# Two stacked attention layers with normalised input, null key and residual

A Trainium2 kernel in Tile, and a series of changes to it. Each change is traced through the code, then its result is given.

For each of two layers the kernel handles every batch as a chain of small steps: load, normalise, transpose, project, attend, output projection and store. Layer 0 reads `x` and writes the DRAM tile `mid`, and layer 1 reads `mid` and writes `out`. Most products are TensorE matmuls on high and low `F32R` parts, softmax runs on ScalarE, VectorE and GpSimd, and 32x32 VectorE transposes are completed by a trip through DRAM tiles named `turned`. The first 64 queries see 64 keys and the last 64 see 128, so each logits tile holds three 64-key blocks between two null columns. The steps are entered in `plan` with times and issued under `tc.manual_schedule`, while Tile supplies the semaphores and hands out the slots of each tag.

## The inputs

The reference program's inputs, by name, type and shape:

~~~text
x: float32 [64, 128, 512]
fside_16xSxS_0: float32 [16, 128, 128]
cond_64: float32 [64, 64]
mask_BxS_bk0: bool [64, 128]
mask_BxS_bf1: bool [64, 128]
L0_cond_g_in: float32 [512]
L0_cond_null_attn_bias: float32 [16]
L0_cond_Wq: float32 [512, 1024]
L0_cond_Wkv: float32 [512, 128]
L0_cond_Wo: float32 [1024, 512]
L0_cond_g_out: float32 [512]
L1_cond_g_norm: float32 [512]
L1_cond_Wq: float32 [512, 1024]
L1_cond_Wkv: float32 [512, 128]
L1_cond_q_scale: float32 [64]
L1_cond_k_scale: float32 [64]
L1_cond_null_attn_bias: float32 [16]
L1_cond_w0: float32 [1, 512]
L1_cond_b0: float32 [512]
L1_cond_g0: float32 [512]
L1_cond_w1: float32 [512, 512]
L1_cond_b1: float32 [512]
L1_cond_g1: float32 [512]
L1_cond_w2: float32 [512, 16]
L1_cond_b2: float32 [16]
L1_cond_Wout: float32 [1024, 512]
L1_cond_g_out: float32 [512]
~~~

## The kernel

This version passes the check below. Parts that the changes do not touch are left out, as marked.

~~~python
from contextlib import ExitStack
import concourse.bass as bass
import concourse.tile as tile
from concourse import mybir
from concourse.masks import make_identity
from concourse._compat import with_exitstack
F32 = mybir.dt.float32
F32R = mybir.dt.float32r
I32 = mybir.dt.int32
U8 = mybir.dt.uint8
AF = mybir.ActivationFunctionType
ALU = mybir.AluOpType
AX = mybir.AxisListType
PSUM = bass.MemoryType.PSUM
P = 128
S = 128
DIM = 512
H = 16
DH = 64
NC = DIM // P
NP = H // 2
NQ = H * DH
WC = 18 * DH
BANKS = (
# ... lines 25 to 27 left out
KEYC = (16 * DH, 0)
VALC = (17 * DH, DH)
QHEADS = (((14, 16),), ((0, 4), (4, 8), (8, 12), (12, 16)))
QCOLS = (((0, 16, 0),), ((0, 16, 2 * DH),))
HQ = S // 2
KC = 3 * HQ
KN = KC + 2
NT = 4
SQ = 32
NS = S // SQ
SCALED = (1, 3)
MB = 2
EPS = 1e-5
NEG = -1e38
BIG = 3e38
NORM2_MIN = 1e-24
ENGINES = {
# ... lines 45 to 50 left out
def tile_two_attention_layers(ctx: ExitStack, tc: tile.TileContext, a, out: bass.AP):
    nc = tc.nc
    x = a["x"]
    B = x.shape[0]
    def pool(name, bufs, **kw):
        return ctx.enter_context(tc.tile_pool(name=name, bufs=bufs, **kw))
    const = pool("const", 1)
    def cons(shape, name, dt=F32):
        return const.tile(shape, dt, tag=name, name=name)
# ... lines 60 to 70 left out
    mid = pdr.tile([B, S, DIM], F32, tag="mid", name="mid")
    bias1 = pdr.tile([P, 4, 2, KN], F32, tag="bias1", name="bias1")
    ident = cons([P, P], "ident")
    neghalf = cons([P, 7], "neghalf")
    NB = 2
# ... lines 76 to 91 left out
    def pow_neghalf(t, n):
        nc.gpsimd.tensor_tensor(t, t, neghalf[:, 0:n], ALU.pow)
    def ln_stats(src, root=True):
        st = p4.tile([P, 6], F32, tag="st", name="st")
        nc.vector.bn_stats(st, src)
        mv = p4.tile([P, 2], F32, tag="mv", name="mv")
        nc.vector.bn_aggr(mv, st)
        rs = p4.tile([P, 1], F32, tag="rs", name="rs")
        if root:
            ln_root((mv, rs))
        return mv, rs
    def ln_root(stats):
        mv, rs = stats[0:2]
        nc.gpsimd.tensor_scalar_add(rs, mv[:, 1:2], EPS)
        pow_neghalf(rs, 1)
    def split_lo(lo, src, hi):
        nc.vector.tensor_tensor(lo, src, hi.bitcast(F32), ALU.subtract)
    def in_both(t, row):
        for m in range(2):
            nc.sync.dma_start(out=t[m * DH : (m + 1) * DH, :], in_=row[:, None])
    def null_bias(L):
        t = p1.tile([P, 4, 2], F32, tag=f"nbias{L}", name="nbias")
# ... lines 114 to 120 left out
    def null_halves(L, col):
        hi, lo = nulls[L]
        nc.vector.tensor_copy(hi, col)
        split_lo(lo, col, hi)
    def prep_layer(L, w, raws):
        g_in, Wq, Wkv = (a[n] for n in names[L][0:3])
        def first():
            w["gin"] = p1.tile([P, NC], F32, tag=f"gin{L}", name="gin")
            with nc.allow_non_contiguous_dma(reason="512 gains, once"):
                nc.sync.dma_start(out=w["gin"], in_=g_in.rearrange("(c p) -> p c", p=P))
            w["wh"] = wts.tile([P, NC, WC], F32R, tag=f"wh{L}", name="wh")
            w["wl"] = wts.tile([P, NC, WC], F32R, tag=f"wl{L}", name="wl")
        def load(c):
            cs = slice(c * P, (c + 1) * P)
            raw = w["raw", c] = raws(c)
            for h0, nh, n0 in QCOLS[L]:
                nc.sync.dma_start(
                    out=raw[:, n0 : n0 + nh * DH], in_=Wq[cs, h0 * DH : (h0 + nh) * DH]
                )
            nk_ = 1 if VALC[L] == KEYC[L] + DH else 2
            for n0, k0 in ((KEYC[L], 0), (VALC[L], DH))[0:nk_]:
                width = 2 * DH // nk_
                nc.sync.dma_start(out=raw[:, n0 : n0 + width], in_=Wkv[cs, k0 : k0 + width])
        def high(c, n0=0, n1=WC):
            nc.scalar.activation(
                w["wh"][:, c, n0:n1], w["raw", c][:, n0:n1], AF.Copy,
                scale=w["gin"][:, c : c + 1],
            )
        def low(c, n0=0, n1=WC):
            nc.vector.scalar_tensor_tensor(
                w["wl"][:, c, n0:n1], w["raw", c][:, n0:n1], w["gin"][:, c : c + 1],
                w["wh"][:, c, n0:n1].bitcast(F32), ALU.mult, ALU.subtract,
            )
        return first, load, high, low
    def prep_out(L, w, raws, held):
        Wo = a[names[L][3]].rearrange("(c p) m -> p c m", p=P)
        tags = ("woh", "wol") if L == 0 else ("wh0", "wl0")
        def first():
            for k, part in enumerate(("woh", "wol")):
                w[part] = wts.tile([P, NP, DIM], F32R, tag=tags[k], name=part)
        def load(m):
            w["rawo", m] = raws(m)
            nc.sync.dma_start(out=w["rawo", m], in_=Wo[:, held * m : held * m + held, :])
        def part(hp):
            return w["rawo", hp // held][:, hp % held, :]
        def high(hp):
            if "woh" not in w:
                first()
            nc.scalar.copy(w["woh"][:, hp, :], part(hp))
        def low(hp):
            split_lo(w["wol"][:, hp, :], part(hp), w["woh"][:, hp, :])
        def gain():
            w["gout"] = p1.tile([P, DIM], F32, tag="gout", name="gout")
            nc.sync.dma_start(out=w["gout"], in_=a[names[L][4]].partition_broadcast(P))
# ... lines 175 to 177 left out
    def by_column(t):
        return t.rearrange("p (c k b) -> p c b k", b=2, k=SQ)
    def columns(t):
        return t.rearrange("p (c b k) -> p c b k", b=2, k=SQ)
    def causal():
        both = p1.tile([P, KC + S], F32, tag="yn", name="causal")
# ... lines 184 to 194 left out
    def load_bias0(g):
        raw = p1.tile([P, 2, KC], F32, tag=f"o{'hl'[g % 2]}{g // 2}", name="rawb")
# ... lines 197 to 205 left out
    def place_null(out, nb):
        nc.scalar.copy(out[:, :, 0 :: KN - 1], nb[:, :, None].to_broadcast([P, 2, 2]))
    def bias0(raw, hidden, nb, out):
        nc.gpsimd.tensor_tensor(
            raw, raw, hidden[:, None, :].to_broadcast([P, 2, KC]), ALU.add
        )
        for t in range(2):
            nc.scalar.copy(columns(out[:, t, 1 : KC + 1]), by_column(raw[:, t, :]))
        place_null(out, nb)
    def prep_bias1():
        d = {}
        def rows():
            big = wts.tile([P, 7, DIM], F32, tag="wh1", name="rows")
# ... lines 219 to 224 left out
            d["w1"] = wts.tile([P, NC, DIM], F32, tag="wl1", name="w1")
# ... lines 226 to 244 left out
        def null_norm():
            nn = d["nn"] = cons([P, 1], "nn")
            nc.vector.scalar_tensor_tensor(ks2, ks2, 8.0, d["ksc"], ALU.mult, ALU.mult)
            sq = p2.tile([P, DH], F32, tag="sq", name="sq")
            nc.vector.tensor_tensor(sq, nk, nk, ALU.mult)
            nc.vector.tensor_reduce(nn, sq, AX.X, ALU.add)
        def null_root():
            nc.gpsimd.tensor_scalar_max(d["nn"], d["nn"], NORM2_MIN)
            pow_neghalf(d["nn"], 1)
        def null_key():
            col = d["nn"]
            nc.vector.scalar_tensor_tensor(
                col, col, d["q_scale"], d["k_scale"], ALU.mult, ALU.mult
            )
            nc.vector.scalar_tensor_tensor(col, col, 8.0, nkcol, ALU.mult, ALU.mult)
            null_halves(1, col)
        def position():
            posi = d["posi"] = p4.tile([P, 1], I32, tag="posi", name="posi")
            nc.gpsimd.iota(posi, [[0, 1]], base=0, channel_multiplier=1)
        def first():
            d["h"] = p1.tile([P, 2, DIM], F32, tag="work", name="h0")
            h = d["h"][:, 0, :]
            pos = p4.tile([P, 1], F32, tag="pos", name="pos")
            nc.vector.tensor_copy(pos, d["posi"])
            nc.vector.scalar_tensor_tensor(h, d["w0"], pos, d["b0"], ALU.mult, ALU.add)
            d["stats"] = ln_stats(h, root=False)
        def second():
            ps = d["ps"] = ps_tr.tile([P, DIM], F32, tag="tr", name="ps_h1")
            for c in range(NC):
                nc.tensor.matmul(
                    ps, d["hT", 0][:, c, :], d["w1"][:, c, :],
                    start=(c == 0), stop=(c == NC - 1),
                )
        def third():
            d["h"] = p1.tile([P, 2, DIM], F32, tag="work", name="h1")
            h = d["h"][:, 0, :]
            nc.vector.tensor_tensor(h, d["ps"], d["b1"], ALU.add)
            d["stats"] = ln_stats(h, root=False)
        def root():
            ln_root(d["stats"])
        def half(n):
            mv, rs = d["stats"]
            h = d["h"][:, 0, :]
            nc.vector.scalar_tensor_tensor(
                h, h, mv[:, 0:1], d[f"g{n}"], ALU.subtract, ALU.mult
            )
            nc.vector.tensor_scalar(h, h, rs, 0.5, ALU.mult, ALU.mult)
        def tanh():
            nc.scalar.activation(d["h"][:, 1, :], d["h"][:, 0, :], AF.Tanh)
        def silu():
            h, th = (d["h"][:, k, :] for k in range(2))
            nc.vector.scalar_tensor_tensor(h, th, 1.0, h, ALU.add, ALU.mult)
        def turn():
            ps = d["ps"] = ps_tr.tile([P, NC, P], F32, tag="tr", name="ps_hT")
            for c in range(NC):
                nc.tensor.transpose(ps[:, c, :], d["h"][:, 0, c * P : (c + 1) * P], ident)
        def turned(n):
            nc.vector.tensor_copy(d["hT", n], d["ps"])
        def table():
            pst = d["ps"] = ps_tr.tile([H, P], F32, tag="tr", name="ps_table")
            for c in range(NC):
                nc.tensor.matmul(
                    pst, d["w2"][:, c, :], d["hT", 1][:, c, :],
                    start=(c == 0), stop=(c == NC - 1),
                )
        def rows_of_table():
            work = p1.tile([P, 2, DIM], F32, tag="work", name="table")
# ... lines 312 to 314 left out
            scratch = pdr.tile([2, 8, 2 * P], F32, tag="scratch", name="scratch")
# ... lines 316 to 318 left out
            d["raw"] = wts.tile([P, 4, 2, KC], F32, tag="wh1", name="raw_bias")
# ... lines 320 to 329 left out
            d["bias"] = wts.tile([P, 4, 2, KN], F32, tag="wl1", name="bias1")
        def in_order(g):
            for t in range(2):
                nc.scalar.copy(
                    columns(d["bias"][:, g, t, 1 : KC + 1]), by_column(d["raw"][:, g, t, ::-1])
                )
            place_null(d["bias"][:, g], d["nb"][:, g])
            nc.sync.dma_start(out=bias1[:, g], in_=d["bias"][:, g])
# ... lines 338 to 350 left out
    def mask_rows(L, b):
        g = b // MB
        if (L, g) not in mu8s:
            mu8 = mu8s[L, g] = p2.tile([P, MB, KC], U8, tag="mu8", name="mu8")
            rows = masks[L][g * MB : (g + 1) * MB]
            nc.sync.dma_start(out=mu8[:, :, HQ:KC], in_=rows.partition_broadcast(P))
            nc.sync.dma_start(out=mu8[:, :, 0:HQ], in_=rows[:, 0:HQ].partition_broadcast(P))
# ... lines 358 to 368 left out
    class Duo:
        def __init__(self, d):
            self.d = d
            self.done = set()
            self.x, self.ps, self.q = {}, {}, {}
        def input(self, part, i):
            if part not in self.x:
                self.x[part] = p1.tile([P, NC, 2, P], F32R, tag=part, name=part)
            return self.x[part][:, :, i, :]
        def direct(self, n, k, chunks=None):
# ... lines 379 to 382 left out
            for i in steps:
                hp, i = divmod(i, 3 * NC)
                c, m = divmod(i, 3)
                if hp == 0 and i == 0:
# ... lines 387 to 389 left out
                    self.ps[n] = pool_.tile([P, 2 - n // 3, 2, P], F32, tag=tag, name="pqT")
# ... lines 391 to 397 left out
        def queries(self, n):
            if n not in self.q:
                self.q[n] = [
                    p1.tile([P, 2, 2, 2, HQ], F32R, tag=f"qT{part}{n}", name="qT")
                    for part in "hl"
                ]
            return self.q[n]
        def parts(self, n):
            for t in self.queries(n):
                yield t.rearrange("p b f m r -> p m (b f) r")[:, 0 : 2 - n // 3]
            yield self.ps[n].rearrange("p m b (f r) -> p m (b f) r", r=HQ)
        def direct_high(self, n):
            hi, _, src = self.parts(n)
            nc.scalar.copy(hi, src)
        def direct_low(self, n):
            hi, lo, src = self.parts(n)
            split_lo(lo, src, hi)
    class Batch:
        def __init__(self, L, b, t):
            self.L, self.b, self.t = L, b, t
            self.w = ws[L]
            self.src = (x if L == 0 else mid)[b]
            self.done = set()
            self.duo = duos[b // 2] if L == 0 else None
            self.ps, self.rn = {}, {}
            self.q, self.pt_q, self.rows = {}, {}, {}
            self.sim, self.s, self.tt, self.turned = {}, {}, {}, {}
            self.pT, self.av, self.oh, self.ol = {}, {}, {}, {}
        def load(self, tag=None):
            self.x = p2.tile([P, DIM], F32, tag=tag or "x", name="x")
            nc.sync.dma_start(out=self.x, in_=self.src)
            if not tag:
                self.load_mask()
        def load_mask(self):
            mask_rows(self.L, self.b)
        def reload(self):
            self.xr = p2.tile([P, DIM], F32, tag="xr", name="xr")
            nc.sync.dma_start(out=self.xr, in_=self.src)
        def stats(self):
            self.st_x = ln_stats(self.x, root=False)
        def root(self):
            ln_root(self.st_x)
            mv, rs = self.st_x
            self.shift = p4.tile([P, 1], F32, tag="shift", name="shift")
            nc.gpsimd.tensor_scalar(self.shift, mv[:, 0:1], rs, -1.0, ALU.mult, ALU.mult)
        def norm(self):
            xn = p2.tile([P, DIM], F32, tag="xn", name="xn")
            o, i = xn, self.x
            if self.t > 3:
                o = o.rearrange("p (c b k) -> p c b k", c=NC, b=NS)
                i = i.rearrange("p (c k b) -> p c b k", c=NC, b=NS)
            nc.scalar.activation(o, i, AF.Identity, bias=self.shift, scale=self.st_x[1])
            self.x = xn
        def turn_x(self):
            if self.t < 4:
                pt = ps_tr.tile([P, NC, P], F32, tag="tr", name="pt_x")
                for c in range(NC):
                    nc.tensor.transpose(pt[:, c, :], self.x[:, c * P : (c + 1) * P], ident)
                self.xT = pt.rearrange("p c (i q) -> p i c q", q=SQ)
                return
            tt = self.tt["x"] = p2.tile([P, NS, NC, SQ], F32, tag="tt", name="tt")
            nc.vector.transpose(
                tt.rearrange("p b c i -> p c b i"),
                self.x.rearrange("p (c b k) -> p c b k", c=NC, b=NS),
            )
        def send_x(self):
            if self.t > 3:
                self.turned["x"] = pdr.tile(
                    [NS, P, NC * SQ], F32, tag=f"turnedx{self.t % 2}", name="turned"
                )
                nc.sync.dma_start(
                    out=self.turned["x"].rearrange("i (k b) n -> (i k) b n", b=NS),
                    in_=self.tt["x"].rearrange("p b c i -> p b (c i)"),
                )
        def fetch_x(self):
            if self.t > 3:
                self.xT = p1.tile([P, NS, NC, SQ], F32, tag="xT", name="xT")
                nc.sync.dma_start(
                    out=self.xT.rearrange("p i c q -> p i (c q)"),
                    in_=self.turned["x"].rearrange("i p n -> p i n"),
                )
        def input(self, part):
            if self.duo:
                return self.duo.input(part, self.b % 2)
            return p1.tile([P, NC, P], F32R, tag=part, name=part)
        def norm_high(self):
            self.xh = self.input("xh")
            nc.scalar.copy(self.by_square(self.xh), self.xT)
        def norm_low(self):
            self.xl = self.input("xl")
            engine = nc.vector if self.t < 4 else nc.gpsimd
            engine.tensor_tensor(
                self.by_square(self.xl), self.xT, self.by_square(self.xh).bitcast(F32),
                ALU.subtract,
            )
        def project(self, n, k, steps=None, columns=None):
# ... lines 494 to 498 left out
            for i in steps or range(e * k, e * k + e):
                if n not in self.ps:
                    self.ps[n] = ps_q.tile([P, nn], F32, tag="q", name="pq")
# ... lines 502 to 507 left out
        def first_query(self, n):
            h0, h1 = QHEADS[self.L][n]
            return BANKS[self.L][n][1] - (h1 - h0) * DH if self.L else 0
        def take(self, n):
# ... lines 512 to 514 left out
            if self.L == 0:
                self.rows[n] = p1.tile([P, (h1 - h0) * DH], F32, tag="q0", name="q")
# ... lines 517 to 519 left out
            if n == 0:
                cols = [KEYC[1]] + cols
                self.rn = p4.tile([P, H + 1], F32, tag="rn", name="rn")
            rn = self.norms(n)
            for k, c in enumerate(cols):
                sq = p2.tile([P, DH], F32, tag="sq", name="sq")
# ... lines 526 to 528 left out
        def norms(self, n):
            h0, h1 = QHEADS[1][n]
            return self.rn[:, h0 + (n > 0) : h1 + 1]
        def power(self, n):
            rn = self.norms(n)
            nc.gpsimd.tensor_scalar_max(rn, rn, NORM2_MIN)
            pow_neghalf(rn, rn.shape[1])
        def part(self, columns, n, width):
            e = columns[self.L] - BANKS[self.L][n][0]
            return self.ps[n][:, e : e + width]
        def value(self):
            self.v = p4.tile([P, DH], F32, tag="v", name="v")
            nc.vector.tensor_tensor(self.v, self.part(VALC, 0, DH), nvrow, ALU.subtract)
        def early_value(self):
            self.ve = p4.tile([P, DH], F32, tag="ve", name="ve")
            nc.sync.dma_start(out=self.ve[HQ:S], in_=self.v[0:HQ])
        def key(self):
            self.mx, self.den = (
                p4.tile([P, 4, 2, 2], F32, tag=name, name=name) for name in ("mx", "den")
            )
            self.rd = p4.tile([P, 4, 2, 3], F32, tag="rd", name="rd")
            self.kd = p1.tile([P, 2, DH], F32, tag="kd", name="kd")
            k2 = self.part(KEYC, 0, DH)[:, None, :].to_broadcast([P, 2, DH])
            if self.L == 0:
                nc.vector.tensor_scalar_mul(self.kd, k2, DH**-0.5)
            else:
                nc.vector.scalar_tensor_tensor(
                    self.kd, k2, self.rn[:, 0:1],
                    ks2[:, None, :].to_broadcast([P, 2, DH]), ALU.mult, ALU.mult,
                )
        def scale(self, n):
# ... lines 560 to 563 left out
            self.rows[n] = p1.tile([P, nh * DH], F32, tag=("q0", "q1")[n % 2], name="q")
# ... lines 565 to 570 left out
        def key_T(self):
            self.pk = ps_tr.tile([P, P], F32, tag="tr", name="pt_k")
            nc.tensor.transpose(self.pk, self.kd.rearrange("p t d -> p (t d)"), ident)
        def key_parts(self, t):
            half = slice(t * DH, (t + 1) * DH)
            for k in (self.kh, self.kl):
                yield columns(k[half, t, 1 : S + 1])
            yield by_column(self.pk[half, :])
        def null_part(self, t, k):
            if self.b < NB:
# ... lines 581 to 584 left out
                )
        def key_high(self):
            self.kh, self.kl = kbh[self.t % NB], kbl[self.t % NB]
            for t in range(2):
                hi, _, src = self.key_parts(t)
                nc.scalar.copy(hi, src)
                self.null_part(t, 0)
        def key_low(self):
            for t in range(2):
                hi, lo, src = self.key_parts(t)
                split_lo(lo, src, hi)
                self.null_part(t, 1)
        def query_T(self, n):
            m = (QHEADS[self.L][n][1] - QHEADS[self.L][n][0]) // 2
            pt = self.pt_q[n] = ps_tr.tile([P, m, P], F32, tag="tr", name="pt_q")
            for k in range(m):
                nc.tensor.transpose(pt[:, k, :], self.rows[n][:, k * P : (k + 1) * P], ident)
        def query_parts(self, n):
# ... lines 603 to 607 left out
            if n not in self.q:
                part = "hl"[self.t % 2]
                self.q[n] = p1.tile([P, 2, 2, 2, HQ], F32R, tag=f"qT{part}{n}", name="qT")
# ... lines 611 to 613 left out
        def query_high(self, n):
            hi, _, src = self.query_parts(n)
            nc.scalar.copy(hi, src)
        def query_low(self, n):
            hi, lo, src = self.query_parts(n)
            split_lo(lo, src, hi)
        def mask(self):
            self.mrow = mask_row(self.L, self.b)
        def bias_mask(self, g):
            s = self.s[g] = ps.tile([P, 2, KN], F32, tag="s", name="s")
            nc.gpsimd.tensor_tensor(
                s, self.w["bias", g], self.mrow[:, None, :].to_broadcast([P, 2, KN]), ALU.add,
            )
        def query(self, g, f):
            for k in range(2):
                t = self.duo.q[g][k][:, self.b % 2, f] if self.L == 0 else self.q[g][:, k, f]
                yield t.rearrange("p m r -> p (m r)")
        def logits(self, g):
            sim = self.sim[g] = ps_sim.tile([P, 2 * (KN + 2)], F32, tag="sim", name="sim")
            for f in range(2):
                qh, ql = self.query(g, f)
                kh, kl = (k[:, :, 0 : HQ * (f + 1) + 2] for k in (self.kh, self.kl))
                o = self.of_half(sim, f)
                nc.tensor.matmul(o, qh, kh, start=True, stop=False)
                nc.tensor.matmul(o, qh, kl, start=False, stop=False)
                nc.tensor.matmul(o, ql, kh, start=False, stop=True)
        def of_half(self, sim, f):
            o = sim[:, 0 : 2 * (HQ + 2)] if f == 0 else sim[:, 2 * (HQ + 2) :]
            return o.rearrange("p (t k) -> p t k", t=2)
        def keys(self, f):
            return slice((HQ + 1) * f, HQ + 1 + f * (S + 1))
        def peak(self, g):
            for f in range(2):
                for t in range(2):
                    s = self.s[g][:, t, self.keys(f)]
                    nc.vector.tensor_tensor_reduce(
                        s, self.of_half(self.sim[g], f)[:, t, f : (HQ + 1) * (f + 1)], s, -1.0,
                        BIG, ALU.add, ALU.min, self.mx[:, g, t, f : f + 1],
                    )
        def exps(self, g):
            for f in range(2):
                for t in range(2):
                    s = self.s[g][:, t, self.keys(f)]
                    nc.scalar.activation(
                        s, s, AF.Exp, bias=self.mx[:, g, t, f : f + 1], scale=-1.0,
                        accum_out=self.den[:, g, t, f : f + 1],
                    )
        def recip(self, g):
            den, rd = self.den[:, g], self.rd[:, g]
            nc.vector.reciprocal(rd[:, :, 0:1], den[:, :, 0:1])
            nc.vector.reciprocal(rd[:, :, 1:3], den[:, :, 1:2].to_broadcast([P, 2, 2]))
        def by_scale(self, g):
            return self.L == 1 and g in SCALED
        def weigh_scaled(self, g):
            if self.by_scale(g):
                for f in range(2):
                    for t in range(2):
                        s = self.s[g][:, t, 1 + f * HQ : 1 + HQ + f * S]
                        nc.scalar.activation(s, s, AF.Copy, scale=self.rd[:, g, t, f : f + 1])
        def weigh(self, g):
            if not self.by_scale(g):
                s = self.s[g][:, :, 1 : KC + 1].rearrange("p t (c k) -> p t c k", k=HQ)
                nc.gpsimd.tensor_tensor(
                    s, s, self.rd[:, g, :, :, None].to_broadcast([P, 2, 3, HQ]), ALU.mult
                )
        def turn(self, g):
            h, e = divmod(g, 2)
            if h not in self.tt:
                self.tt[h] = p2.tile([P, 6, 2, 2, SQ], F32, tag="tt", name="tt")
            nc.vector.transpose(
                self.tt[h][:, :, e].rearrange("p b t i -> p t b i"),
                self.s[g][:, :, 1 : KC + 1].rearrange("p t (b k) -> p t b k", k=SQ),
            )
        def send(self, h):
            self.turned[h] = pdr.tile(
                [3, P, 2, 4 * SQ], F32, tag=f"turned{h}{self.t % 2}", name="turned"
            )
            nc.sync.dma_start(
                out=self.turned[h].rearrange("c p b n -> p c (b n)"),
                in_=self.tt[h].rearrange("p (c b) g t i -> p c (b g t i)", b=2),
            )
        def fetch(self, h):
            if not self.pT:
                self.pT["early"] = p1.tile([P, 4, 4 * SQ], F32, tag="pTe", name="pTe")
            self.pT[h] = p1.tile([P, 4, 4 * SQ], F32, tag=f"pT{h}", name="pT")
            early = self.pT["early"][h * HQ : (h + 1) * HQ]
            for c, to in ((0, early), (1, self.pT[h][0:HQ]), (2, self.pT[h][HQ:S])):
                nc.sync.dma_start(
                    out=to,
                    in_=self.turned[h][c].rearrange("(i k) b n -> (k b) i n", i=NS),
                )
        def product(self, h, f, v, w):
            for t in range(2):
                nc.tensor.matmul(
                    self.av[h][t * DH : (t + 1) * DH, :, f, :], v,
                    w.rearrange("p (m i) (g t q) -> p t g m i q", m=2, t=2, q=SQ)[:, t]
                    .rearrange("p g m i q -> p g (m i) q"),
                    start=True, stop=True,
                )
        def values(self, h):
            self.av[h] = ps_tr.tile([P, 4, 2, HQ], F32, tag="tr", name="av")
            self.product(h, 1, self.v, self.pT[h])
        def values_early(self):
            for h, v in enumerate((self.v, self.ve)):
                half = slice(h * HQ, (h + 1) * HQ)
                self.product(h, 0, v[half], self.pT["early"][half])
        def by_square(self, o):
            return o.rearrange("p c (i q) -> p i c q", q=SQ)
        def values_high(self, h):
            self.oh[h] = p1.tile([P, 4, 2, HQ], F32R, tag=f"oh{h}", name="oh")
            nc.scalar.activation(self.oh[h], self.av[h], AF.Identity, bias=nvcol)
        def values_low(self, h):
            self.ol[h] = p1.tile([P, 4, 2, HQ], F32R, tag=f"ol{h}", name="ol")
            nc.vector.scalar_tensor_tensor(
                self.ol[h], self.av[h], nvcol, self.oh[h].bitcast(F32), ALU.add, ALU.subtract
            )
        def output(self, c):
            w = self.w
            if c == 0:
                self.y = ps_y.tile([P, DIM], F32, tag="y", name="y")
# ... lines 734 to 741 left out
        def out_stats(self):
            self.st = ln_stats(self.y, root=False)
        def out_root(self):
            ln_root(self.st)
        def out_norm(self):
            self.yn = p1.tile([P, DIM], F32, tag="yn", name="yn")
            nc.vector.scalar_tensor_tensor(
                self.yn, self.y, self.st[0][:, 0:1], self.w["gout"], ALU.subtract, ALU.mult
            )
        def residual(self):
            nc.vector.scalar_tensor_tensor(
                self.xr, self.yn, self.st[1], self.xr, ALU.mult, ALU.add
            )
        def store(self):
            nc.sync.dma_start(out=(mid if self.L == 0 else out)[self.b], in_=self.xr)
    ws = ({}, {})
    duos = [Duo(d) for d in range(B // 2)]
    items = [[Batch(L, b, L * B + b) for b in range(B)] for L in range(2)]
    def do(item, step):
        if step not in item.done:
            item.done.add(step)
            name, *args = step
            getattr(item, name)(*args)
    def begin():
        w = ws[0]
        raw = wts.tile([P, NC, WC], F32, tag="wh1", name="raw")
        rawo = wts.tile([P, NP, DIM], F32, tag="wl1", name="rawo")
        first, load, high, low = prep_layer(0, w, lambda c: raw[:, c, :])
        outs = prep_out(0, w, lambda m: rawo[:, 4 * m : 4 * m + 4, :], 4)
        duo, pair, more = duos[0], items[0][0:2], items[0][2:4]
        def do_all(which, *steps):
            for step in steps:
                for b in which:
                    do(b, (step,))
        def load_x(which, tag):
            for b in which:
                b.load(tag)
                b.done.add(("load",))
# ... lines 780 to 799 left out
        sq = p2.tile([P, DH], F32, tag="sq", name="sq")
# ... lines 801 to 809 left out
        for c in range(NC):
            if c:
                high(c)
            low(c)
        def direct(n, *steps):
            duo.direct(n, None, [
                3 * NC * hp + 3 * c + m for hp in range(2 - n // 3) for c, m in steps
            ])
# ... lines 818 to 823 left out
        for n in range(NT):
            direct(n, *((c, m) for c in range(half, NC) for m in range(3)))
            for k in range(6 - 3 * (n // 3)):
                duo.done.add(("direct", n, k))
            do(duo, ("direct_high", n))
            do(duo, ("direct_low", n))
# ... lines 830 to 834 left out
        for b in pair:
            for k in range(3):
                do(b, ("project", 0, k))
            for step in ("key", "value", "early_value"):
                do(b, (step,))
            if b is pair[0]:
                do(b, ("take", 0))
                do(b, ("key_T",))
                do(b, ("key_high",))
                do(b, ("key_low",))
        do_all(more, "norm_high", "norm_low", "send_x", "fetch_x")
        do(pair[0], ("mask",))
        for g in range(4):
            w["bias", g] = wts.tile([P, 2, KN], F32, tag=f"bias{g}", name="bias0")
            bias0(rawb[g], hidden, nb[:, g], w["bias", g])
        return outs
    STEPS = (
        (
# ... lines 853 to 874 left out
            (3.74862, 0, ("project", 0, 1)), (3.75359, 0, ("project", 0, 2)),
            (3.75856, 0, ("take", 0)), (3.76354, 0, ("key",)), (3.77348, 0, ("value",)),
            (3.77845, 0, ("key_T",)), (3.78343, 0, ("key_high",)),
            (3.78348, 0, ("early_value",)), (3.78840, 0, ("key_low",)),
            (3.79337, 0, ("query_T", 0)), (3.79834, 0, ("query_high", 0)),
            (3.80331, 0, ("query_low", 0)), (3.80829, 0, ("bias_mask", 0)),
            (3.81326, 0, ("logits", 0)), (3.81823, 0, ("peak", 0)), (3.82320, 0, ("exps", 0)),
# ... lines 882 to 884 left out
            (3.86796, 0, ("weigh", 1)), (3.87293, 0, ("turn", 1)), (3.87790, 0, ("send", 0)),
            (3.88287, 0, ("fetch", 0)), (3.88785, 0, ("bias_mask", 2)),
            (3.89282, 0, ("logits", 2)), (3.89779, 0, ("peak", 2)), (3.90276, 0, ("exps", 2)),
            (3.90773, 0, ("recip", 2)), (3.91271, 0, ("weigh", 2)), (3.91768, 0, ("turn", 2)),
            (3.92265, 0, ("bias_mask", 3)), (3.92762, 0, ("logits", 3)),
            (3.93260, 0, ("peak", 3)), (3.93757, 0, ("exps", 3)), (3.94254, 0, ("recip", 3)),
            (3.94751, 0, ("weigh", 3)), (3.95249, 0, ("turn", 3)), (3.95746, 0, ("send", 1)),
            (3.96243, 0, ("fetch", 1)), (3.96740, 0, ("values", 0)),
            (3.97238, 0, ("values", 1)), (3.97735, 0, ("values_early",)),
            (3.98232, 0, ("values_high", 0)), (3.98729, 0, ("values_low", 0)),
            (3.99227, 0, ("values_high", 1)), (3.99724, 0, ("values_low", 1)),
            (4.00221, 0, ("output", 0)), (4.00718, 0, ("output", 1)),
            (4.01215, 0, ("output", 2)), (4.01713, 0, ("output", 3)),
# ... lines 898 to 902 left out
            (4.07680, 1, ("project", 0, 1)), (4.08177, 1, ("project", 0, 2)),
            (4.08674, 1, ("take", 0)), (4.09171, 1, ("key",)), (4.10166, 1, ("value",)),
            (4.10663, 1, ("key_T",)), (4.11160, 1, ("key_high",)),
            (4.11166, 1, ("early_value",)), (4.11657, 1, ("key_low",)),
            (4.12155, 1, ("query_T", 0)), (4.12652, 1, ("query_high", 0)),
            (4.13149, 1, ("query_low", 0)), (4.13646, 1, ("bias_mask", 0)),
            (4.14144, 1, ("logits", 0)), (4.14641, 1, ("peak", 0)), (4.15138, 1, ("exps", 0)),
# ... lines 910 to 912 left out
            (4.19613, 1, ("weigh", 1)), (4.20110, 1, ("turn", 1)), (4.20608, 1, ("send", 0)),
            (4.21105, 1, ("fetch", 0)), (4.21602, 1, ("bias_mask", 2)),
            (4.22099, 1, ("logits", 2)), (4.22597, 1, ("peak", 2)), (4.23094, 1, ("exps", 2)),
            (4.23591, 1, ("recip", 2)), (4.24088, 1, ("weigh", 2)), (4.24586, 1, ("turn", 2)),
            (4.25083, 1, ("bias_mask", 3)), (4.25580, 1, ("logits", 3)),
            (4.26077, 1, ("peak", 3)), (4.26575, 1, ("exps", 3)), (4.27072, 1, ("recip", 3)),
            (4.27569, 1, ("weigh", 3)), (4.28066, 1, ("turn", 3)), (4.28564, 1, ("send", 1)),
            (4.29061, 1, ("fetch", 1)), (4.29558, 1, ("values", 0)),
            (4.30055, 1, ("values", 1)), (4.30552, 1, ("values_early",)),
            (4.31050, 1, ("values_high", 0)), (4.31547, 1, ("values_low", 0)),
            (4.32044, 1, ("values_high", 1)), (4.32541, 1, ("values_low", 1)),
            (4.33039, 1, ("output", 0)), (4.33536, 1, ("output", 1)),
            (4.34033, 1, ("output", 2)), (4.34530, 1, ("output", 3)),
# ... lines 926 to 931 left out
        (
            (7.20000, ("load",)), (7.20818, ("stats",)), (7.21636, ("root",)),
            (7.22455, ("norm",)), (7.23273, ("turn_x",)), (7.24091, ("send_x",)),
            (7.24909, ("fetch_x",)), (7.25727, ("mask",)), (7.26545, ("norm_high",)),
            (7.27364, ("norm_low",)), (7.28182, ("project", 0, 0)),
            (7.29000, ("project", 0, 1)), (7.29818, ("project", 0, 2)), (7.30636, ("take", 0)),
            (7.32273, ("power", 0)), (7.33091, ("key",)), (7.33909, ("value",)),
            (7.34727, ("key_T",)), (7.34909, ("early_value",)), (7.35545, ("key_high",)),
            (7.36364, ("key_low",)), (7.37182, ("scale", 0)), (7.38000, ("query_T", 0)),
            (7.38818, ("query_high", 0)), (7.39636, ("query_low", 0)),
            (7.40455, ("project", 1, 0)), (7.41273, ("project", 1, 1)),
            (7.42091, ("project", 1, 2)), (7.42909, ("take", 1)), (7.43727, ("power", 1)),
            (7.44545, ("scale", 1)), (7.45364, ("query_T", 1)), (7.46182, ("query_high", 1)),
            (7.47000, ("query_low", 1)), (7.47818, ("project", 2, 0)),
            (7.48636, ("project", 2, 1)), (7.49455, ("project", 2, 2)), (7.50273, ("take", 2)),
            (7.51091, ("power", 2)), (7.51909, ("scale", 2)), (7.52727, ("query_T", 2)),
            (7.53545, ("query_high", 2)), (7.54364, ("query_low", 2)),
            (7.55182, ("project", 3, 0)), (7.56000, ("project", 3, 1)),
            (7.56818, ("project", 3, 2)), (7.57636, ("take", 3)), (7.58455, ("power", 3)),
            (7.59273, ("scale", 3)), (7.60091, ("query_T", 3)), (7.60909, ("query_high", 3)),
            (7.61727, ("query_low", 3)), (7.63364, ("bias_mask", 0)), (7.64182, ("logits", 0)),
            (7.65000, ("peak", 0)), (7.65818, ("exps", 0)), (7.66636, ("recip", 0)),
# ... lines 954 to 956 left out
            (7.74818, ("weigh", 1)), (7.75636, ("turn", 1)), (7.76455, ("send", 0)),
            (7.77273, ("fetch", 0)), (7.78091, ("bias_mask", 2)), (7.78909, ("logits", 2)),
            (7.79727, ("peak", 2)), (7.80545, ("exps", 2)), (7.81364, ("recip", 2)),
            (7.82182, ("weigh_scaled", 2)), (7.83000, ("weigh", 2)), (7.83818, ("turn", 2)),
            (7.84636, ("bias_mask", 3)), (7.85455, ("logits", 3)), (7.86273, ("peak", 3)),
            (7.87091, ("exps", 3)), (7.87909, ("recip", 3)), (7.88727, ("weigh_scaled", 3)),
            (7.89545, ("weigh", 3)), (7.90364, ("turn", 3)), (7.91182, ("send", 1)),
            (7.92000, ("fetch", 1)), (7.92818, ("values", 0)), (7.93636, ("values", 1)),
            (7.94455, ("values_early",)), (7.95273, ("values_high", 0)),
            (7.96091, ("values_low", 0)), (7.96909, ("values_high", 1)),
            (7.97727, ("values_low", 1)), (7.98545, ("output", 0)), (7.99364, ("output", 1)),
            (8.00182, ("output", 2)), (8.01000, ("output", 3)), (8.01818, ("output", 4)),
# ... lines 969 to 973 left out
    OUT_STEPS = (
        (
            (-1114.32, "high", 7), (-980.40, "high", 2), (-683.58, "high", 0), (-617.27, "high", 1), (-469.49, "low", 7), (-450.74, "low", 2), (-310.34, "high", 6),
            (-265.85, "high", 3), (-240.91, "high", 4),
            (-114.51, "low", 0),
            (-38.67, "low", 1), (-32.66, "high", 5), (68.37, "gain"), (78.53, "low", 3), (109.89, "low", 4),
            (110.17, "low", 5), (114.05, "low", 6),
        ),
        (
            (34.21, "high", 1), (45.26, "high", 2), (48.75, "bias", 0), (52.17, "bias", 2),
            (65.73, "bias", 1), (69.21, "high", 0), (69.96, "low", 2), (70.10, "high", 3),
            (71.27, "low", 3), (71.88, "load", 3), (76.22, "low", 0), (76.64, "low", 1),
            (77.60, "high", 7), (77.98, "low", 7), (80.87, "bias", 3), (82.63, "load", 2),
            (84.80, "high", 4), (86.63, "high", 5), (87.50, "low", 4), (95.09, "high", 6), (97.41, "low", 5), (98.96, "low", 6), (104.32, "gain"), ),
    )
    SPAN = (32.5, 17.0)
    START = (0, B // 2 * SPAN[0] + 106.105)
    ROOM = 0.0
    plan = []
    def at(L, time, f, *args):
        plan.append((START[L] + time, f, *args))
    for d, duo in enumerate(duos):
        for time, i, step in STEPS[0]:
            at(0, (d + time) * SPAN[0], do, duo if i < 0 else items[0][2 * d + i], step)
    for b, item in enumerate(items[1]):
        for time, step in STEPS[1]:
            at(1, (b + time) * SPAN[1], do, item, step)
    with tc.manual_schedule(engines=ENGINES):
        outs = begin()
        for time, name, *args in OUT_STEPS[0]:
            at(0, time, outs[name], *args)
        def with_room(time, steps):
            for kind, f, *args in steps:
                if kind in ("turn", "products"):
                    time += (ROOM - time) % SPAN[0]
                else:
                    time += 0.01 if kind in ("turned", "sums") else 5
                at(0, time, f, *args)
            return time
        time = with_room(5 * SPAN[0], prep_bias1())
        first, load, high, low = prep_layer(
            1, ws[1], lambda c: stg.tile([P, WC], F32, tag="stage", name="raw")
        )
        steps = [("", first)]
        for c in range(NC):
            steps += [
                ("", load, c), ("ACT", high, c), ("DVE", low, c),
            ]
        time = with_room(time, steps)
        assert time < (B // 2 - 1) * SPAN[0]
        def rawo(m):
            held, tag = (p1, "work") if m % 2 else (stg, "stage")
            return held.tile([P, 2, DIM], F32, tag=tag, name="rawo")
        outs1 = prep_out(1, ws[1], rawo, 2)
        for m in range(2):
            at(0, time, outs1["load"], m)
        def bias(g):
            ws[1]["bias", g] = wts.tile([P, 2, KN], F32, tag=f"bias{g}", name="bias")
            nc.sync.dma_start(out=ws[1]["bias", g], in_=bias1[:, g])
        outs1["bias"] = bias
        for time, name, *args in OUT_STEPS[1]:
# ... lines 1035 to 1037 left out
_INS = [
# ... lines 1039 to 1045 left out
def kernel(**inputs):
# ... lines 1047 to 1053 left out
    for name in _INS:
        arr = _np.ascontiguousarray(inputs[name])
        arrays[f"in_{name}_dram"] = arr
        args[name] = nc.dram_tensor(
            f"in_{name}_dram", arr.shape, _mybir.dt.from_np(arr.dtype), kind="ExternalInput"
        ).ap()
    out = nc.dram_tensor(
# ... lines 1061 to 1067 left out
~~~

## The check

Each version is built for the chip and then run in the instruction-level simulator with its race detector on. The run must end, and the outputs must be finite and agree with the reference within bounds. A version can fail by a data race (a PSUM bank conflict among them), a semaphore race, a deadlock, NaN or inf, wrong values, a read of memory that it has not written, or a refusal by the build. The simulator fills memory that was never written with NaN and refuses most reads of bytes that still belong to an earlier tile. Tile gives a tile its slot at its first write; tiles of one tag take their slots in the order in which the code first writes them, while other ready work may be reordered; a deadlock over slots is found when the kernel is built.

## Change 1, to the kernel above

~~~diff
--- before.py
+++ after.py
@@ -458,7 +458,7 @@
             tt = self.tt["x"] = p2.tile([P, NS, NC, SQ], F32, tag="tt", name="tt")
             nc.vector.transpose(
                 tt.rearrange("p b c i -> p c b i"),
-                self.x.rearrange("p (c b k) -> p c b k", c=NC, b=NS),
+                self.x.rearrange("p (c k b) -> p c b k", c=NC, b=NS),
             )
         def send_x(self):
             if self.t > 3:
~~~

The change makes `turn_x` read `self.x` through the view `(c k b)` instead of `(c b k)` in the vector transpose used when `self.t` exceeds 3. Two things are to be checked: whether the column order that `norm` stores in `xn` is the one that `turn_x` reads, and whether `send_x` and `fetch_x` deliver `xT` with channels in the row order of the weights.

For `self.t > 3`, `norm` writes `xn` through `(c b k)` and reads `self.x` through `(c k b)`. With `NC` and `NS` both 4 and k running to 32, position 32b + k of a 128-column chunk of `xn` holds channel 4k + b of that chunk. `turn_x` now takes entry (c, b, k) from position 4k + b. That position equals 32·(k // 8) + 4·(k % 8) + b, so the channel found there is 16·(k % 8) + 4b + k // 8. The permutation is applied a second time instead of being consumed.

The transpose puts entry k of token block i on partition 32i + k, and `send_x` stores it at row `(k b)`, which is 4k + b. `fetch_x` copies row p to partition p. Row 1 (k = 0, b = 1) therefore carries channel 4, and row 32 (k = 8, b = 0) carries channel 1. `load` places weight row c·128 + p on partition p, so the contraction pairs channels with the wrong weights. Layer 0's first four batches take the `nc.tensor.transpose` path; every later projection comes out wrong.

Verdict: it gives wrong values.

Result: the version gave wrong values.

~~~text
output 0 (64, 128, 512): relative error 8.028e-01 (under 2e-2 is asked for); farthest at (37, 125, 304): 4.115907192230225 for -6.021779537200928
~~~

## Change 2, to the kernel above

~~~diff
--- before.py
+++ after.py
@@ -422,7 +422,7 @@
             self.ps, self.rn = {}, {}
             self.q, self.pt_q, self.rows = {}, {}, {}
             self.sim, self.s, self.tt, self.turned = {}, {}, {}, {}
-            self.pT, self.av, self.oh, self.ol = {}, {}, {}, {}
+            self.oh, self.ol = {}, {}
         def load(self, tag=None):
             self.x = p2.tile([P, DIM], F32, tag=tag or "x", name="x")
             nc.sync.dma_start(out=self.x, in_=self.src)
@@ -537,11 +537,16 @@
             e = columns[self.L] - BANKS[self.L][n][0]
             return self.ps[n][:, e : e + width]
         def value(self):
-            self.v = p4.tile([P, DH], F32, tag="v", name="v")
-            nc.vector.tensor_tensor(self.v, self.part(VALC, 0, DH), nvrow, ALU.subtract)
+            self.v = p4.tile([P, 2, DH], F32, tag="v", name="v")
+            for f in range(2):
+                half = slice(f * HQ, (f + 1) * HQ)
+                nc.vector.tensor_tensor(
+                    self.v[half, f], self.part(VALC, 0, DH)[half], nvrow[half], ALU.subtract
+                )
         def early_value(self):
-            self.ve = p4.tile([P, DH], F32, tag="ve", name="ve")
-            nc.sync.dma_start(out=self.ve[HQ:S], in_=self.v[0:HQ])
+            for f in range(2):
+                here, there = (slice(k * HQ, (k + 1) * HQ) for k in (f, 1 - f))
+                nc.sync.dma_start(out=self.v[there, f], in_=self.v[here, f])
         def key(self):
             self.mx, self.den = (
                 p4.tile([P, 4, 2, 2], F32, tag=name, name=name) for name in ("mx", "den")
@@ -693,30 +698,24 @@
                 in_=self.tt[h].rearrange("p (c b) g t i -> p c (b g t i)", b=2),
             )
         def fetch(self, h):
-            if not self.pT:
-                self.pT["early"] = p1.tile([P, 4, 4 * SQ], F32, tag="pTe", name="pTe")
-            self.pT[h] = p1.tile([P, 4, 4 * SQ], F32, tag=f"pT{h}", name="pT")
-            early = self.pT["early"][h * HQ : (h + 1) * HQ]
-            for c, to in ((0, early), (1, self.pT[h][0:HQ]), (2, self.pT[h][HQ:S])):
-                nc.sync.dma_start(
-                    out=to,
-                    in_=self.turned[h][c].rearrange("(i k) b n -> (k b) i n", i=NS),
-                )
-        def product(self, h, f, v, w):
-            for t in range(2):
-                nc.tensor.matmul(
-                    self.av[h][t * DH : (t + 1) * DH, :, f, :], v,
-                    w.rearrange("p (m i) (g t q) -> p t g m i q", m=2, t=2, q=SQ)[:, t]
-                    .rearrange("p g m i q -> p g (m i) q"),
-                    start=True, stop=True,
-                )
-        def values(self, h):
-            self.av[h] = ps_tr.tile([P, 4, 2, HQ], F32, tag="tr", name="av")
-            self.product(h, 1, self.v, self.pT[h])
-        def values_early(self):
-            for h, v in enumerate((self.v, self.ve)):
-                half = slice(h * HQ, (h + 1) * HQ)
-                self.product(h, 0, v[half], self.pT["early"][half])
+            if h == 0:
+                self.pT = p1.tile([P, 3, 4, 4 * SQ], F32, tag="pT", name="pT")
+            nc.sync.dma_start(
+                out=self.pT[h * HQ : (h + 1) * HQ].rearrange("p c i n -> p (c i) n"),
+                in_=self.turned[h].rearrange("c (i k) b n -> (k b) (c i) n", i=NS),
+            )
+        def values(self):
+            self.av = [ps_tr.tile([P, 4, 2, HQ], F32, tag="tr", name="av") for h in range(2)]
+            for c in (1, 2, 0):
+                for h in range(2):
+                    half = slice(h * HQ, (h + 1) * HQ)
+                    w = self.pT[half, c].rearrange("p (m i) (g t q) -> p t g m i q", m=2, t=2, q=SQ)
+                    for t in range(2):
+                        nc.tensor.matmul(
+                            self.av[h][t * DH : (t + 1) * DH, :, c > 0, :], self.v[half, c > 1],
+                            w[:, t].rearrange("p g m i q -> p g (m i) q"),
+                            start=c < 2, stop=c != 1,
+                        )
         def by_square(self, o):
             return o.rearrange("p c (i q) -> p i c q", q=SQ)
         def values_high(self, h):
@@ -889,8 +888,7 @@
             (3.92265, 0, ("bias_mask", 3)), (3.92762, 0, ("logits", 3)),
             (3.93260, 0, ("peak", 3)), (3.93757, 0, ("exps", 3)), (3.94254, 0, ("recip", 3)),
             (3.94751, 0, ("weigh", 3)), (3.95249, 0, ("turn", 3)), (3.95746, 0, ("send", 1)),
-            (3.96243, 0, ("fetch", 1)), (3.96740, 0, ("values", 0)),
-            (3.97238, 0, ("values", 1)), (3.97735, 0, ("values_early",)),
+            (3.96243, 0, ("fetch", 1)), (3.97238, 0, ("values",)),
             (3.98232, 0, ("values_high", 0)), (3.98729, 0, ("values_low", 0)),
             (3.99227, 0, ("values_high", 1)), (3.99724, 0, ("values_low", 1)),
             (4.00221, 0, ("output", 0)), (4.00718, 0, ("output", 1)),
@@ -917,8 +915,7 @@
             (4.25083, 1, ("bias_mask", 3)), (4.25580, 1, ("logits", 3)),
             (4.26077, 1, ("peak", 3)), (4.26575, 1, ("exps", 3)), (4.27072, 1, ("recip", 3)),
             (4.27569, 1, ("weigh", 3)), (4.28066, 1, ("turn", 3)), (4.28564, 1, ("send", 1)),
-            (4.29061, 1, ("fetch", 1)), (4.29558, 1, ("values", 0)),
-            (4.30055, 1, ("values", 1)), (4.30552, 1, ("values_early",)),
+            (4.29061, 1, ("fetch", 1)), (4.30055, 1, ("values",)),
             (4.31050, 1, ("values_high", 0)), (4.31547, 1, ("values_low", 0)),
             (4.32044, 1, ("values_high", 1)), (4.32541, 1, ("values_low", 1)),
             (4.33039, 1, ("output", 0)), (4.33536, 1, ("output", 1)),
@@ -961,8 +958,7 @@
             (7.84636, ("bias_mask", 3)), (7.85455, ("logits", 3)), (7.86273, ("peak", 3)),
             (7.87091, ("exps", 3)), (7.87909, ("recip", 3)), (7.88727, ("weigh_scaled", 3)),
             (7.89545, ("weigh", 3)), (7.90364, ("turn", 3)), (7.91182, ("send", 1)),
-            (7.92000, ("fetch", 1)), (7.92818, ("values", 0)), (7.93636, ("values", 1)),
-            (7.94455, ("values_early",)), (7.95273, ("values_high", 0)),
+            (7.92000, ("fetch", 1)), (7.93636, ("values",)), (7.95273, ("values_high", 0)),
             (7.96091, ("values_low", 0)), (7.96909, ("values_high", 1)),
             (7.97727, ("values_low", 1)), (7.98545, ("output", 0)), (7.99364, ("output", 1)),
             (8.00182, ("output", 2)), (8.01000, ("output", 3)), (8.01818, ("output", 4)),
~~~

The change fetches all three key blocks into one `pT`, keeps both value halves in a two-slot `v`, and forms the products in one `values` step with accumulation. Two things are to be checked: whether `v[half, c > 1]` holds the value rows matching `pT[half, c]` for each `h`, and whether the `start` and `stop` flags preserve every partial sum within a bank of `av`.

`value` writes tokens 0-63 to rows 0-63 of slot 0 and tokens 64-127 to rows 64-127 of slot 1. `early_value` copies slot 0 down to rows 64-127 and slot 1 up to rows 0-63, so each slot holds one token half on both row halves. By `keys` and `logits`, columns 1-64 and 65-128 of `s` are tokens 0-63, and columns 129-192 are tokens 64-127. These are blocks 0, 1 and 2, which `fetch` lands in `pT[half, c]`. `c > 1` picks slot 1 for block 2 alone, on the same rows as the weights.

`av[h]` holds 4·2·64 = 512 fp32, one bank. In the order 1, 2, 0, block 1 starts the f = 1 columns, block 2 adds with `start` False, and block 0 starts f = 0. The Trainium skill's page "PSUM — Partial Sum Buffer" says that a starting matmul clears bits, not data, so the finished f = 1 sums survive. The two `t` writes use different quadrants, and each bank sees one row half only.

Verdict: it passes the check.

Result: the version passed the check.

## Change 3, on top of change 2

~~~diff
--- before.py
+++ after.py
@@ -537,16 +537,12 @@
             e = columns[self.L] - BANKS[self.L][n][0]
             return self.ps[n][:, e : e + width]
         def value(self):
-            self.v = p4.tile([P, 2, DH], F32, tag="v", name="v")
-            for f in range(2):
-                half = slice(f * HQ, (f + 1) * HQ)
-                nc.vector.tensor_tensor(
-                    self.v[half, f], self.part(VALC, 0, DH)[half], nvrow[half], ALU.subtract
-                )
-        def early_value(self):
-            for f in range(2):
-                here, there = (slice(k * HQ, (k + 1) * HQ) for k in (f, 1 - f))
-                nc.sync.dma_start(out=self.v[there, f], in_=self.v[here, f])
+            self.v = p4.tile([P, DH], F32, tag="v", name="v")
+            nc.vector.tensor_tensor(self.v, self.part(VALC, 0, DH), nvrow, ALU.subtract)
+        def other_value(self):
+            self.vx = p4.tile([P, DH], F32, tag="vx", name="vx")
+            nc.sync.dma_start(out=self.vx[0:HQ], in_=self.v[HQ:S])
+            nc.sync.dma_start(out=self.vx[HQ:S], in_=self.v[0:HQ])
         def key(self):
             self.mx, self.den = (
                 p4.tile([P, 4, 2, 2], F32, tag=name, name=name) for name in ("mx", "den")
@@ -709,10 +705,11 @@
             for c in (1, 2, 0):
                 for h in range(2):
                     half = slice(h * HQ, (h + 1) * HQ)
+                    v = self.v if (c > 1) == (h > 0) else self.vx
                     w = self.pT[half, c].rearrange("p (m i) (g t q) -> p t g m i q", m=2, t=2, q=SQ)
                     for t in range(2):
                         nc.tensor.matmul(
-                            self.av[h][t * DH : (t + 1) * DH, :, c > 0, :], self.v[half, c > 1],
+                            self.av[h][t * DH : (t + 1) * DH, :, c > 0, :], v[half],
                             w[:, t].rearrange("p g m i q -> p g (m i) q"),
                             start=c < 2, stop=c != 1,
                         )
@@ -834,7 +831,7 @@
         for b in pair:
             for k in range(3):
                 do(b, ("project", 0, k))
-            for step in ("key", "value", "early_value"):
+            for step in ("key", "value", "other_value"):
                 do(b, (step,))
             if b is pair[0]:
                 do(b, ("take", 0))
@@ -874,7 +871,7 @@
             (3.74862, 0, ("project", 0, 1)), (3.75359, 0, ("project", 0, 2)),
             (3.75856, 0, ("take", 0)), (3.76354, 0, ("key",)), (3.77348, 0, ("value",)),
             (3.77845, 0, ("key_T",)), (3.78343, 0, ("key_high",)),
-            (3.78348, 0, ("early_value",)), (3.78840, 0, ("key_low",)),
+            (3.78348, 0, ("other_value",)), (3.78840, 0, ("key_low",)),
             (3.79337, 0, ("query_T", 0)), (3.79834, 0, ("query_high", 0)),
             (3.80331, 0, ("query_low", 0)), (3.80829, 0, ("bias_mask", 0)),
             (3.81326, 0, ("logits", 0)), (3.81823, 0, ("peak", 0)), (3.82320, 0, ("exps", 0)),
@@ -901,7 +898,7 @@
             (4.07680, 1, ("project", 0, 1)), (4.08177, 1, ("project", 0, 2)),
             (4.08674, 1, ("take", 0)), (4.09171, 1, ("key",)), (4.10166, 1, ("value",)),
             (4.10663, 1, ("key_T",)), (4.11160, 1, ("key_high",)),
-            (4.11166, 1, ("early_value",)), (4.11657, 1, ("key_low",)),
+            (4.11166, 1, ("other_value",)), (4.11657, 1, ("key_low",)),
             (4.12155, 1, ("query_T", 0)), (4.12652, 1, ("query_high", 0)),
             (4.13149, 1, ("query_low", 0)), (4.13646, 1, ("bias_mask", 0)),
             (4.14144, 1, ("logits", 0)), (4.14641, 1, ("peak", 0)), (4.15138, 1, ("exps", 0)),
@@ -933,7 +930,7 @@
             (7.27364, ("norm_low",)), (7.28182, ("project", 0, 0)),
             (7.29000, ("project", 0, 1)), (7.29818, ("project", 0, 2)), (7.30636, ("take", 0)),
             (7.32273, ("power", 0)), (7.33091, ("key",)), (7.33909, ("value",)),
-            (7.34727, ("key_T",)), (7.34909, ("early_value",)), (7.35545, ("key_high",)),
+            (7.34727, ("key_T",)), (7.34909, ("other_value",)), (7.35545, ("key_high",)),
             (7.36364, ("key_low",)), (7.37182, ("scale", 0)), (7.38000, ("query_T", 0)),
             (7.38818, ("query_high", 0)), (7.39636, ("query_low", 0)),
             (7.40455, ("project", 1, 0)), (7.41273, ("project", 1, 1)),
~~~

The change returns `v` to one slot, puts the half-swapped copy in a new tile `vx` filled by `other_value`, and lets `values` choose between them. Two things are to be checked: whether `(c > 1) == (h > 0)` selects the tile whose `half` holds the value rows of block `c`, and whether `other_value` fills both halves of `vx` before `values` in every schedule.

`value` leaves token p on row p of `v`. `other_value` puts tokens 64-127 on rows 0-63 of `vx` and tokens 0-63 on rows 64-127. Blocks 0 and 1 of `pT` weigh tokens 0-63, and block 2 weighs tokens 64-127. For h = 0, blocks 0 and 1 give False == False and take `v` rows 0-63; block 2 takes `vx` rows 0-63, tokens 64-127. For h = 1, blocks 0 and 1 take `vx` rows 64-127, tokens 0-63; block 2 gives True == True and takes `v` rows 64-127. All six pairs match, and `v[half]` is 64 by 64 for the 64 output partitions.

The two DMAs of `other_value` cover all 128 rows, and Tile makes the readers wait for both. `begin` runs `("key", "value", "other_value")`. `STEPS` has `value`, `other_value`, `values` at 3.77348, 3.78348, 3.97238, at 4.10166, 4.11166, 4.30055, and at 7.33909, 7.34909, 7.93636. `vx` shares pool `p4` with `v`, is first written after it and is last read in the same step, so its slots turn over with those of `v`.

Verdict: it passes the check.

Result: the version passed the check.

## Change 4, to the kernel above

~~~diff
--- before.py
+++ after.py
@@ -101,7 +101,7 @@
             ln_root((mv, rs))
         return mv, rs
     def ln_root(stats):
-        mv, rs = stats[0:2]
+        mv, rs = stats
         nc.gpsimd.tensor_scalar_add(rs, mv[:, 1:2], EPS)
         pow_neghalf(rs, 1)
     def split_lo(lo, src, hi):
@@ -437,17 +437,10 @@
             self.st_x = ln_stats(self.x, root=False)
         def root(self):
             ln_root(self.st_x)
-            mv, rs = self.st_x
-            self.shift = p4.tile([P, 1], F32, tag="shift", name="shift")
-            nc.gpsimd.tensor_scalar(self.shift, mv[:, 0:1], rs, -1.0, ALU.mult, ALU.mult)
         def norm(self):
-            xn = p2.tile([P, DIM], F32, tag="xn", name="xn")
-            o, i = xn, self.x
-            if self.t > 3:
-                o = o.rearrange("p (c b k) -> p c b k", c=NC, b=NS)
-                i = i.rearrange("p (c k b) -> p c b k", c=NC, b=NS)
-            nc.scalar.activation(o, i, AF.Identity, bias=self.shift, scale=self.st_x[1])
-            self.x = xn
+            nc.vector.tensor_scalar(
+                self.x, self.x, self.st_x[0][:, 0:1], self.st_x[1], ALU.subtract, ALU.mult
+            )
         def turn_x(self):
             if self.t < 4:
                 pt = ps_tr.tile([P, NC, P], F32, tag="tr", name="pt_x")
@@ -458,7 +451,7 @@
             tt = self.tt["x"] = p2.tile([P, NS, NC, SQ], F32, tag="tt", name="tt")
             nc.vector.transpose(
                 tt.rearrange("p b c i -> p c b i"),
-                self.x.rearrange("p (c b k) -> p c b k", c=NC, b=NS),
+                self.x.rearrange("p (c k b) -> p c b k", c=NC, b=NS),
             )
         def send_x(self):
             if self.t > 3:
@@ -629,17 +622,17 @@
                 t = self.duo.q[g][k][:, self.b % 2, f] if self.L == 0 else self.q[g][:, k, f]
                 yield t.rearrange("p m r -> p (m r)")
         def logits(self, g):
-            sim = self.sim[g] = ps_sim.tile([P, 2 * (KN + 2)], F32, tag="sim", name="sim")
+            sim = self.sim[g] = ps_sim.tile([P, 2 * KN], F32, tag="sim", name="sim")
             for f in range(2):
                 qh, ql = self.query(g, f)
-                kh, kl = (k[:, :, 0 : HQ * (f + 1) + 2] for k in (self.kh, self.kl))
+                kh, kl = (k[:, :, f : HQ + 1 + f * (HQ + 1)] for k in (self.kh, self.kl))
                 o = self.of_half(sim, f)
                 nc.tensor.matmul(o, qh, kh, start=True, stop=False)
                 nc.tensor.matmul(o, qh, kl, start=False, stop=False)
                 nc.tensor.matmul(o, ql, kh, start=False, stop=True)
         def of_half(self, sim, f):
-            o = sim[:, 0 : 2 * (HQ + 2)] if f == 0 else sim[:, 2 * (HQ + 2) :]
-            return o.rearrange("p (t k) -> p t k", t=2)
+            n = 2 * (HQ + 1)
+            return sim[:, n * f : 2 * n * f + n - 2 * f].rearrange("p (t k) -> p t k", t=2)
         def keys(self, f):
             return slice((HQ + 1) * f, HQ + 1 + f * (S + 1))
         def peak(self, g):
@@ -647,8 +640,8 @@
                 for t in range(2):
                     s = self.s[g][:, t, self.keys(f)]
                     nc.vector.tensor_tensor_reduce(
-                        s, self.of_half(self.sim[g], f)[:, t, f : (HQ + 1) * (f + 1)], s, -1.0,
-                        BIG, ALU.add, ALU.min, self.mx[:, g, t, f : f + 1],
+                        s, self.of_half(self.sim[g], f)[:, t], s, -1.0, BIG, ALU.add, ALU.min,
+                        self.mx[:, g, t, f : f + 1],
                     )
         def exps(self, g):
             for f in range(2):
@@ -987,7 +980,7 @@
             (84.80, "high", 4), (86.63, "high", 5), (87.50, "low", 4), (95.09, "high", 6), (97.41, "low", 5), (98.96, "low", 6), (104.32, "gain"), ),
     )
     SPAN = (32.5, 17.0)
-    START = (0, B // 2 * SPAN[0] + 106.105)
+    START = (0, B // 2 * SPAN[0] + 6.105)
     ROOM = 0.0
     plan = []
     def at(L, time, f, *args):
~~~

The change normalizes `self.x` in place on the vector engine, moves the column permutation into `turn_x`, narrows the key slices in `logits`, and starts layer 1 earlier. Two things are to be checked: whether the `F32R` matmuls accept the 65- and 129-column key runs that `of_half` lays out, and whether `OUT_STEPS[1]` first writes tags `wh0` and `wl0` after layer 0's last reads.

In `of_half` n is 130, so the halves are columns 0-129 and 130-387: two runs of 65 and two of 129. The `logits` slices have the same lengths. Moving widths of 130 and 258 stay under 512, and 388 fp32 fit one bank, so the first place is within these limits.

`prep_out` gives layer 1's `woh` the tag `wh0`, whose one slot (a second for each `wts` tag would pass SBUF's usable 208 KiB a partition) layer 0's `w["wh"]` holds until the last `project`. Counted from `B // 2 * SPAN[0]`, `(34.21, "high", 1)` now falls at 6.105 + 34.21 = 40.3. The last duo's `(4.08177, 1, ("project", 0, 2))` falls at 3.08177·32.5 = 100.2.

The circle closes. The `nc.scalar.copy` into `woh` waits for `wh0`. The slot opens after that `project`, which stands on TensorE behind the first batch's `("logits", 0)` at 91.4. `logits` needs `kh` from the `nc.scalar.copy` of `key_high` at 90.5. That copy stands behind the waiting one on ScalarE, whose written order `tc.manual_schedule` keeps.

Verdict: it deadlocks.

Result: the version deadlocked.

~~~text
DeadlockException: Deadlock detected!
Tile gout_17209 (needed by I-17210, InstDMACopy from kernel.py::174) is waiting for a slot of tag 'gout' (without tag= or offset=, a tile's tag is its name) of pool 'p1' (bufs=1); all of that tag's slots are held by gout_464.
Tile rawo_16668 (needed by I-16669, InstDMACopy from kernel.py::163) is waiting for a slot of tag 'work' of pool 'p1' (bufs=1); all of that tag's slots are held by rawo_5162.
Tile bias_16243 (needed by I-16244, InstDMACopy from kernel.py::1025) is waiting for a slot of tag 'bias0' of pool 'wts' (bufs=1); all of that tag's slots are held by bias0_432.
Tile bias_16552 (needed by I-16553, InstDMACopy from kernel.py::1025) is waiting for a slot of tag 'bias1' of pool 'wts' (bufs=1); all of that tag's slots are held by bias0_437.
[cut]
~~~

## Change 5, to the kernel above

~~~diff
--- before.py
+++ after.py
@@ -702,21 +702,24 @@
                     out=to,
                     in_=self.turned[h][c].rearrange("(i k) b n -> (k b) i n", i=NS),
                 )
-        def product(self, h, f, v, w):
-            for t in range(2):
-                nc.tensor.matmul(
-                    self.av[h][t * DH : (t + 1) * DH, :, f, :], v,
-                    w.rearrange("p (m i) (g t q) -> p t g m i q", m=2, t=2, q=SQ)[:, t]
-                    .rearrange("p g m i q -> p g (m i) q"),
-                    start=True, stop=True,
-                )
-        def values(self, h):
-            self.av[h] = ps_tr.tile([P, 4, 2, HQ], F32, tag="tr", name="av")
-            self.product(h, 1, self.v, self.pT[h])
-        def values_early(self):
-            for h, v in enumerate((self.v, self.ve)):
-                half = slice(h * HQ, (h + 1) * HQ)
-                self.product(h, 0, v[half], self.pT["early"][half])
+        def values(self):
+            self.av = [ps_tr.tile([P, 4, 2, HQ], F32, tag="tr", name="av") for h in range(2)]
+            lower, upper = slice(0, HQ), slice(HQ, S)
+            early = self.pT["early"]
+            for sets in (
+                ((0, 1, self.v, self.pT[0], lower), (1, 1, self.v, self.pT[1], upper)),
+                ((1, 1, self.v, self.pT[1], lower), (0, 1, self.v, self.pT[0], upper)),
+                ((0, 0, self.v, early, lower), (1, 0, self.ve, early, upper)),
+            ):
+                first = sets[0][0:2] == (0, 1)
+                for h, f, v, w, half in sets:
+                    for t in range(2):
+                        nc.tensor.matmul(
+                            self.av[h][t * DH : (t + 1) * DH, :, f, :], v[half],
+                            w[half].rearrange("p (m i) (g t q) -> p t g m i q", m=2, t=2, q=SQ)
+                            [:, t].rearrange("p g m i q -> p g (m i) q"),
+                            start=first, stop=not first,
+                        )
         def by_square(self, o):
             return o.rearrange("p c (i q) -> p i c q", q=SQ)
         def values_high(self, h):
@@ -889,8 +892,7 @@
             (3.92265, 0, ("bias_mask", 3)), (3.92762, 0, ("logits", 3)),
             (3.93260, 0, ("peak", 3)), (3.93757, 0, ("exps", 3)), (3.94254, 0, ("recip", 3)),
             (3.94751, 0, ("weigh", 3)), (3.95249, 0, ("turn", 3)), (3.95746, 0, ("send", 1)),
-            (3.96243, 0, ("fetch", 1)), (3.96740, 0, ("values", 0)),
-            (3.97238, 0, ("values", 1)), (3.97735, 0, ("values_early",)),
+            (3.96243, 0, ("fetch", 1)), (3.97238, 0, ("values",)),
             (3.98232, 0, ("values_high", 0)), (3.98729, 0, ("values_low", 0)),
             (3.99227, 0, ("values_high", 1)), (3.99724, 0, ("values_low", 1)),
             (4.00221, 0, ("output", 0)), (4.00718, 0, ("output", 1)),
@@ -917,8 +919,7 @@
             (4.25083, 1, ("bias_mask", 3)), (4.25580, 1, ("logits", 3)),
             (4.26077, 1, ("peak", 3)), (4.26575, 1, ("exps", 3)), (4.27072, 1, ("recip", 3)),
             (4.27569, 1, ("weigh", 3)), (4.28066, 1, ("turn", 3)), (4.28564, 1, ("send", 1)),
-            (4.29061, 1, ("fetch", 1)), (4.29558, 1, ("values", 0)),
-            (4.30055, 1, ("values", 1)), (4.30552, 1, ("values_early",)),
+            (4.29061, 1, ("fetch", 1)), (4.30055, 1, ("values",)),
             (4.31050, 1, ("values_high", 0)), (4.31547, 1, ("values_low", 0)),
             (4.32044, 1, ("values_high", 1)), (4.32541, 1, ("values_low", 1)),
             (4.33039, 1, ("output", 0)), (4.33536, 1, ("output", 1)),
@@ -961,8 +962,7 @@
             (7.84636, ("bias_mask", 3)), (7.85455, ("logits", 3)), (7.86273, ("peak", 3)),
             (7.87091, ("exps", 3)), (7.87909, ("recip", 3)), (7.88727, ("weigh_scaled", 3)),
             (7.89545, ("weigh", 3)), (7.90364, ("turn", 3)), (7.91182, ("send", 1)),
-            (7.92000, ("fetch", 1)), (7.92818, ("values", 0)), (7.93636, ("values", 1)),
-            (7.94455, ("values_early",)), (7.95273, ("values_high", 0)),
+            (7.92000, ("fetch", 1)), (7.93636, ("values",)), (7.95273, ("values_high", 0)),
             (7.96091, ("values_low", 0)), (7.96909, ("values_high", 1)),
             (7.97727, ("values_low", 1)), (7.98545, ("output", 0)), (7.99364, ("output", 1)),
             (8.00182, ("output", 2)), (8.01000, ("output", 3)), (8.01818, ("output", 4)),
~~~

The change merges the three value steps into one `values` that splits each 128-row product into 64-row halves, accumulates the halves in `av`, and sets `start` only in the first group. Two things are to be checked: whether the `f` = 0 columns' written-bits are clear when their `start=False` matmuls run, and whether successive `lower` and `upper` matmuls into one bank of `av` are kept apart.

Only the first group has `start` True. Its four matmuls write the f = 1 columns of `av[0]` and `av[1]`, with `t` covering partitions 0-63 and 64-127. Each `av` is 512 fp32, one bank. By the Trainium skill's page "PSUM — Partial Sum Buffer", a starting matmul clears the written-bits of the whole bank on its quadrants and sets those of its own columns. The second group touches f = 1 only, so the f = 0 bits are clear when the third group runs.

The first group ends with `(1, 1, self.v, self.pT[1], upper)`: rows 64-127 into `av[1]`, t = 0 then t = 1. The second opens with `(1, 1, self.v, self.pT[1], lower)`: rows 0-63 into the same bank, again partitions 0-63 at t = 0. With 64 rows each, these are two row tiles, which the array runs concurrently, each writing 256 columns. The same page leaves their ordering to software, and no line waits between them. The two writes race in `av[1]`; `av[0]` meets the same pair of row tiles later, where `(0, 0, self.v, early, lower)` follows `(0, 1, self.v, self.pT[0], upper)`.

Verdict: it fails with a data race.

Result: the version failed with a data race.

~~~text
PsumBankConflict: PSUM bank conflict (core 0): PE WRITE(av_586) and the earlier PE WRITE(av_586) both use PSUM bank 4, partitions 0-31, and nothing orders them: the earlier instruction is PE instruction #153 and engine PE is only synchronized with PE instructions through #150. PSUM collision: two Tensor Engine matmuls from different row tiles (stationary operands at SBUF partitions 64 and 0, tiling mode 64x64) write the same PSUM bank quadrant (partitions 0-63 and 0-63) without ordering. The PE array runs different row tiles of one tiling mode concurrently; on trn2 this is NRT error 1004 (PSUM_COLLISION) at 4 or more fp32 columns per matmul and silently wrong sums at 1-2 columns. Order the two with a semaphore wait, or put them on different banks. (neuron-cc's scheduler fences such pairs, in a pass concourse does not run; Tile serializes the accesses to each PSUM bank.)
[cut]
~~~
